# A change to a kernel

A Trainium2 kernel in raw Bass. Each change is traced through the code before it is run; then its result is given, and at the end why.

## The inputs

From the reference program:

~~~python
kernel_name = 'mk_flamingo_gated_d1_seqx_r4_45ef9e'
~~~

The reference program's inputs, by name, type and shape:

~~~text
x: float32 [4, 512, 512]
ctx_1024: float32 [4, 512, 256]
g_xattn: float32 [1]
g_ffn: float32 [1]
L0_xattn_in_proj_w: float32 [512, 256]
L0_xattn_conv_w: float32 [512, 1, 4]
L0_xattn_conv_b: float32 [512]
L0_xattn_x_proj_w: float32 [48, 512]
L0_xattn_dt_proj_w: float32 [512, 16]
L0_xattn_dt_proj_b: float32 [512]
L0_xattn_A_log: float32 [512, 16]
L0_xattn_D: float32 [512]
L0_ffn_w1: float32 [2048, 512]
L0_ffn_w2: float32 [2048, 512]
L0_ffn_w3: float32 [512, 2048]
~~~

## The kernel

This version passes the check below. Parts that the changes do not touch are left out, as marked.

~~~python
from contextlib import ExitStack
import concourse.bass as bass
from concourse import mybir
from concourse.alu_op_type import AluOpType as ALU
ACT = mybir.ActivationFunctionType
AX = mybir.AxisListType
F32 = mybir.dt.float32
BF16 = mybir.dt.bfloat16
F8 = mybir.dt.float8e4
F16 = mybir.dt.float16
P = 128
NB, L, DM = 4, 512, 512
DC = 256
NS, RANK = 16, 16
NE = DM // P
KC = DC // P
FF = 2048
KF = FF // P
NCH = FF // 512
TAPS = 4
WCOLS = DM * FF // P
GN = 2
STEPS = NS // GN
PER = NE * STEPS
ALL = NB * PER
NH = 6
LEAD = 4
MAGIC = 12582912.0
MAGIC16 = 1536.0
FRONT = {1: -1, 2: 8, 3: 17}
TOTAL = 19
PAIR = {2: 25, 3: 37, 4: 49, 5: 64, 6: 87, 7: 99}
ROWS = RANK + 2 * NS
WC = 2048
NW = 3 * WCOLS // WC
SPLIT = (2, 3)
HALF = L // 2
END = 13
SLOTS = ALL - LEAD + 1
TILE = (38, 44, 50, 56, 70, 76, 82, 88, 94, 100, 106, 112, 118, 124, 130, 136)
def tile_slot(i):
    return TILE[i]
BY_VECTOR = (14, 16, 25, 45, 49, 53, 62, 67, 68, 73, 77)
def c_by_vector(k):
    return k in BY_VECTOR
def split(k):
    return k // PER in SPLIT
# ... lines 48 to 56 left out
    def now(self):
        return self.sem, self.n
    def of(self, mark):
        return self.sem, self.at[mark] if self.known else self.at.get(mark, self.step)
def build(nc, book, x, ctx_t, in_w, xp_w, dt_w, weights, consts, out):
    u_dram = nc.dram_tensor("u_scratch", [NB, P, NE, L], F32).ap()
    xd_dram = nc.dram_tensor("xd_scratch", [NB, ROWS, L], F32).ap()
    with ExitStack() as ctx:
        def sb(name, shape, dt=F32):
            return ctx.enter_context(nc.sbuf_tensor(name, shape, dt))
        def sem(name):
            return ctx.enter_context(nc.semaphore(name))
        def line(name):
            return Line(sem("s_" + name), book, name)
        def loads(name):
            return Line(sem("d_" + name), book, name, 16)
# ... lines 73 to 85 left out
        dbank = [ctx.enter_context(nc.psum_tensor(f"da{i}", [P, GN, L], F32)) for i in range(2)]
        bank_y, bank_a, bank_b, bank_t = [ctx.enter_context(nc.psum_tensor(f"bank_{n}", [P, 512], F32))
# ... lines 88 to 157 left out
        PV, PA, PG = line("prep_vector"), line("prep_scalar"), line("prep_pool")
        FV, FA, FP = line("front_vector"), line("front_scalar"), line("front_tensor")
        GV, GA, GP = line("softplus_vector"), line("softplus_scalar"), line("dt_proj_tensor")
        HA = line("state_scalar")
        CV = line("vector_products")
        BV, BP = line("first_products"), line("first_rows_of_b")
        ZV, ZA, ZG, ZP = line("z_vector"), line("z_scalar"), line("z_pool"), line("z_tensor")
        WV, WA, WP = line("weight_vector"), line("weight_scalar"), line("weight_tensor")
        YV, YA = line("y_vector"), line("y_scalar")
        MV, MA, MP, MG = line("mlp_vector"), line("mlp_scalar"), line("mlp_tensor"), line("mlp_pool")
# ... lines 168 to 170 left out
        def where(k):
            return k // PER, k // STEPS % NE, k % STEPS
# ... lines 173 to 175 left out
        def quarters(of):
            return of.rearrange("p (n t) -> p n t", n=4)
        def flat(of):
            return of.rearrange("p a b -> p (a b)")
# ... lines 180 to 263 left out
        def dt_scalar(act, g):
            act.wait_ge(*GP.of(("dt", g)))
            ins = act.activation(dt2[g % 4], dt_bank(g)[:, :], ACT.Softplus)
            if g:
                GA.did(ins)
                ins = act.activation(dt_bank(g)[:, :], dt_bank(g)[:, :], ACT.Softplus)
            GA.did(ins, ("dt", g))
        def du_vector(v, g):
            v.wait_ge(*GA.of(("dt", g)))
            if g >= NE:
                v.wait_ge(*d_u[g // 2 % 2].of(g // 2))
                v.wait_ge(s_m1, m1_done(STEPS * (g - 3) - 1))
            GV.did(v.tensor_tensor(du2[g % 4], dt_bank(g)[:, :] if g else dt2[0], u2[g % 4], ALU.mult), ("du", g))
# ... lines 277 to 331 left out
            if 0 <= e < NE and (k - FRONT[b]) % 2 == 0:
                v.wait_ge(*FA.of(("th", b, e)))
                if e % 2 == 0 and b > 1:
                    v.wait_ge(*d_uw[e // 2].of(b - 1))
                FV.did(v.scalar_tensor_tensor(out=u_s[:, e, :], in0=conv_bank(e)[:, :], scalar=1.0, in1=vbuf[e % 2],
                                              op0=ALU.add, op1=ALU.mult), ("u", b, e))
        def front_tensor(pe, b, k):
            e, odd = (k - FRONT[b]) // 2, (k - FRONT[b]) % 2
            if 0 <= e < NE and not odd:
                if e == 0:
                    pe.wait_ge(*d_ctx[b % 2].of(b))
                if b == 1 and e == 1:
                    pe.wait_ge(*GV.of(("du", 2)))
                    pe.wait_ge(*BV.of(2))
                elif e >= 2:
                    pe.wait_ge(*FV.of(("u", b, e - 2)))
                elif b > 1:
                    pe.wait_ge(*FV.of(("u", b - 1, e + 2)))
                in_proj(pe, b, e, in_bank(b, e))
            if 0 <= e < NE and odd:
                conv_tensor(pe, b, e)
            if 0 <= e - 1 < NE and odd:
                x_proj(pe, b, e - 1)
        def row_statistics(v, i):
            b, t = i // NE, i % NE
            if t == 0:
                if b == 0:
                    v.wait_ge(*d_x.of(0))
                else:
                    v.wait_ge(*d_stage[(1, 2, 0)[b - 1]].of(("x", b)))
            rows = (xin[:, t, :], *(stage[n][:, t * L:(t + 1) * L] for n in (1, 2, 0)))[b]
            ZV.did(v.bn_stats(xbn[:, i % 4, :], rows), ("rows", i))
            if i:
                v.wait_ge(*ZV.of(("rows", i - 1)))
                ZV.did(v.bn_aggr(xmv[:, i - 1, :], xbn[:, (i - 1) % 4, :]))
            if i == 15:
                v.wait_ge(*ZV.of(("rows", i)))
                ZV.did(v.bn_aggr(xmv[:, i, :], xbn[:, i % 4, :]), "rows")
        def variance_scalar(act):
            act.wait_ge(*ZV.of("rows"))
            act.wait_ge(*PV.of("consts"))
            ZA.did(act.activation(rstd_h, xmv[:, :, 1], ACT.Identity, bias=eps), "var")
        def z_scales(act, b):
            n = slice(NE * b, NE * (b + 1))
            if b == 0:
                act.wait_ge(*ZG.of("rstd"))
                act.activation(rstd_h, rstd, ACT.Copy, scale=0.5)
            for i in range(NE * b, NE * (b + 1)):
                ins = act.activation(zmr[:, i:i + 1], xmv[:, i, 0:1], ACT.Copy, scale=rstd[:, i:i + 1])
            ZA.did(ins)
            act.wait_ge(*ZA.now())
            act.activation(zbias[:, n], zmr[:, n], ACT.Copy, scale=-1.0)
            ZA.did(act.activation(zbias_h[:, n], zmr[:, n], ACT.Copy, scale=-0.5), ("scales", b))
        def z_slot(i):
            return (26, 28, 30, 31, 36, 43, 48, 55, 69, 75, 81, 86, 98, 105, 111, 117)[i]
        def z_turn_slot(i):
            return (27, 29, 31, 32, 38, 44, 50, 56, 70, 76, 82, 88, 100, 106, 112, 119)[i]
        def z_turned_by(i):
            return i - NE if i < NE * (NB - 1) else i - NE + 1
        def z_turned_in(i):
            return i + NE if i < 2 * NE else i + NE - 1 if 2 * NE < i < 3 * NE + 1 else None
        def z_parts(i):
            b, q = i // NE, i % NE
            if b not in SPLIT:
                return [(slice(0, L), i, xin[:, q, :])]
            h, p = q // 2, q % 2
            return [(slice(HALF * j, HALF * (j + 1)), NE * b + 2 * p + j,
                     xin[:, 2 * p + j, HALF * h:HALF * (h + 1)]) for j in range(2)]
        def z_at(i):
            return xr if i < NE else gbuf[:, i % NE, :]
        def z_scalar(act, i):
            b, q = i // NE, i % NE
            if i == 0:
                act.wait_ge(*GV.of(("du", NE + 1)))
            elif b == 0:
                act.wait_ge(*ZP.of(("zt", i - 1)))
            else:
                if q == 0:
                    act.wait_ge(*d_x.of(b))
                act.wait_ge(*MA.of(("xr", i - NE)))
                if i == NE:
                    act.wait_ge(*GV.of(("du", NE)))
                else:
                    act.wait_ge(*MV.of(("g", z_turned_by(i) - 1, NCH - 1)))
            act.wait_ge(*ZA.of(("scales", b)))
            for part, n, rows in z_parts(i):
                act.activation(z_at(i)[:, part], rows, ACT.Identity, bias=zbias[:, n:n + 1], scale=rstd[:, n:n + 1])
                ins = act.activation((bank_a if b else bank_b)[:, part], rows, ACT.Tanh,
                                     bias=zbias_h[:, n:n + 1], scale=rstd_h[:, n:n + 1])
            ZA.did(ins, ("z", i))
        def z_vector(v, i):
            v.wait_ge(*ZA.of(("z", i)))
            ZV.did(v.scalar_tensor_tensor(out=z_at(i), in0=(bank_a if i >= NE else bank_b)[:, :], scalar=1.0,
                                          in1=z_at(i), op0=ALU.add, op1=ALU.mult), ("zz", i))
        def z_turn_tensor(pe, i):
            b, q = i // NE, i % NE
            pe.wait_ge(*ZV.of(("zz", i)))
            if i == 0:
                pe.wait_ge(*FA.of(("xd", NB - 1)))
            elif b == 0:
                pe.wait_ge(*YV.of(("p", i - 1)))
            else:
                pe.wait_ge(*MA.of(("xqT", z_turned_by(i))))
            for c in range(NE):
                mm = pe.transpose(bank_t[:, c * P:(c + 1) * P], z_at(i)[:, c * P:(c + 1) * P], ident[:, :])
            ZP.did(mm, ("zt", i))
        def z_turn_scalar(act, i):
            act.wait_ge(*ZP.of(("zt", i)))
            if i == NE:
                act.wait_ge(*WV.of("gx"))
            ZA.did(act.activation(gbuf[:, i % NE, :], bank_t[:, :], ACT.Identity, scale=gx_h), ("gT", i))
        def columns(of, q):
            return of[:, :, q * P:(q + 1) * P]
# ... lines 445 to 456 left out
        def gate(v, g):
            b, q = g // NE, g % NE
            v.wait_ge(s_sum, STEPS * (g + 1))
            v.wait_ge(*ZA.of(("gT", g)))
            YV.did(v.tensor_tensor(bank_y[:, :], bank_y[:, :], gbuf[:, q, :], ALU.mult))
            if b in SPLIT:
                h, p = q // 2, q % 2
                if p == 0:
                    for t in (2 * h, 2 * h + 1):
                        v.wait_ge(*d_out[t].of(NE * (b - 2) + t))
                v.wait_ge(*YV.now())
                to, rows = [of[:, 2 * h:2 * h + 2, 2 * p * P:2 * (p + 1) * P].rearrange("p c (j d) -> p j c d", j=2)
                            for of in (x2[b % 2], xin)]
                YV.did(v.tensor_tensor(to, bank_y[:, :].rearrange("p (j c d) -> p j c d", j=2, c=2), rows, ALU.add),
                       ("y", g))
                return
            if g == NE:
                v.wait_ge(*WA.of(("sign", NW - 1)))
            v.wait_ge(*YV.now())
            YV.did(v.tensor_tensor(columns(x2[b % 2], q), by_rows(bank_y[:, :]), columns(xin, q), ALU.add), ("y", g))
# ... lines 477 to 547 left out
        def m1_done(k):
            return k - 1
        def times_b(g_, k):
            b, q, s = where(k)
            g = k // STEPS
            if k >= NH:
                g_.wait_ge(s_sum, k - NH + 1)
            if s == 0 or k == 2:
                g_.wait_ge(*GV.of(("du", g)))
            if split(k):
                b, h, q, n = where_split(k)
                t = slice(HALF * h, HALF * (h + 1))
                if h == 0 and q == 0:
                    g_.wait_ge(*d_bb[n // GN].of(b))
                    g_.wait_ge(*d_bb[n // GN + 1].of(b))
                ins = g_.tensor_tensor(quarters(flat(hh[k % NH])),
                                       du2[g % 4][:, HALF * (q % 2):HALF * (q % 2 + 1)].unsqueeze(1).to_broadcast(
                                           [P, 4, HALF]), bb[:, n:n + 4, t], ALU.mult)
            else:
                if q == (1 if b == 0 and s < 2 else 0):
                    g_.wait_ge(*d_bb[s].of(b))
                ins = g_.tensor_tensor(hh[k % NH][:, :, :], du2[g % 4].unsqueeze(1).to_broadcast([P, GN, L]),
                                       bb[:, s * GN:(s + 1) * GN, :], ALU.mult)
            ins.then_inc(s_m1, 1)
        def exp(act, k, parts=(0, 1)):
            b, q, s = where(k)
            g = k // STEPS
            if 0 in parts:
                if k < 2:
                    act.wait_ge(*PV.of("zeros"))
                elif c_by_vector(k - 2):
                    act.wait_ge(*CV.of(k - 2))
                    if split(k - 2) and where_split(k - 2)[1] == 0:
                        act.wait_ge(*HA.of(k - 2))
                else:
                    act.wait_ge(s_scan, k - 1)
                if k == 0:
                    act.wait_ge(*PV.of("a_neg"))
                if s == 0 and g < NE:
                    act.wait_ge(*GA.of(("dt", g)))
            if split(k):
                b, h, q, n = where_split(k)
                da = quarters(flat(dbank[k % 2]))
                if 0 in parts and (k % PER < 2 or h == 0 and c_by_vector(k - 2)):
                    act.activation(da[:, :, 0], zero4[:, :], ACT.Copy)
                first = 1 - h
                for j in [2 * part + i for part in parts for i in range(2)]:
                    ins = act.activation(da[:, j, first:HALF],
                                         dt2[g % 4][:, HALF * (q % 2) + first:HALF * (q % 2 + 1)], ACT.Exp,
                                         scale=a_neg[:, q, n + j:n + j + 1])
            else:
                if 0 in parts and c_by_vector(k - 2):
                    act.activation(dbank[k % 2][:, :, 0], heads[:, :], ACT.Copy)
                for j in parts:
                    ins = act.activation(dbank[k % 2][:, j, 1:L], dt2[g % 4][:, 1:L], ACT.Exp,
                                         scale=a_neg[:, q, s * GN + j:s * GN + j + 1])
            if 1 in parts:
                ins.then_inc(s_exp, 1)
# ... lines 606 to 653 left out
        def times_c(g_, k):
            b, q, s = where(k)
            g_.wait_ge(s_scan, k + 1)
            if split(k):
                b, h, q, n = where_split(k)
                t = slice(HALF * h, HALF * (h + 1))
                if h == 0:
                    g_.wait_ge(*HA.of(k))
                    if q == 0:
                        g_.wait_ge(*d_cc[n // GN].of(b))
                        g_.wait_ge(*d_cc[n // GN + 1].of(b))
                ins = g_.tensor_tensor(quarters(flat(hh[k % NH])), quarters(flat(hh[k % NH])), cc[:, n:n + 4, t],
                                       ALU.mult)
            else:
                if q == 0:
                    g_.wait_ge(*d_cc[s].of(b))
                ins = g_.tensor_tensor(hh[k % NH][:, :, :], hh[k % NH][:, :, :], cc[:, s * GN:(s + 1) * GN, :],
                                       ALU.mult)
            ins.then_inc(s_m2, 1)
# ... lines 673 to 712 left out
        LAST = NB * NE - 1
# ... lines 714 to 755 left out
        def cfac_pool(g_, i, n):
            t = i % NE
            g_.wait_ge(*MA.of(("v1", i)))
            MG.did(g_.tensor_tensor(cfac[:, t:t + n], v1[:, t:t + n], nhalf[:, 0:n], ALU.pow), ("cfac", i))
# ... lines 760 to 898 left out
        def peak_vector(v, i, half):
            v.wait_ge(*MV.of(("h", i, 2 * half + 1)))
            MV.did(v.tensor_reduce(amh[:, half:half + 1], h_at(i)[:, 2 * half:2 * half + 2, :].rearrange(
                "p a b -> p (a b)"), AX.X, ALU.max, apply_absolute_value=True), ("peak", i, half))
        def v2_at(i):
            return ssv[:, 2:3] if at_end(i) else ssv[:, 1:2]
        def scales_vector(v, i, part):
            t = i % NE
            if part == 0:
                v.wait_ge(*MV.of(("peak", i, NCH - 1 if at_end(i) else 1)))
                if at_end(i):
                    MV.did(v.tensor_scalar(am1, amh[:, 0:1], amh[:, 1:2], amh[:, 2:3], ALU.max, ALU.max))
                else:
                    MV.did(v.tensor_scalar(am1, amh[:, 0:1], amh[:, 1:2], None, ALU.max))
                v.wait_ge(*MV.now())
                MV.did(v.reciprocal(ram1, am1))
            if part == 1:
                v.wait_ge(*MG.of(("rh", i)))
                v.wait_ge(*MV.now())
                MV.did(v.tensor_scalar(rk_most, rh, kk[:, t:t + 1], 127e5, ALU.mult, ALU.mult))
                MV.did(v.tensor_scalar(rk_am, rh, kk[:, t:t + 1], am1, ALU.mult, ALU.mult))
                v.wait_ge(*MV.now())
                MV.did(v.tensor_scalar(csh, ram1, 127.0, rk_most, ALU.mult, ALU.min), ("csh", i))
                MV.did(v.tensor_scalar(fin[i % 2], rk_am, 1e-5, g3d, ALU.max, ALU.mult), ("fin", i))
                v.wait_ge(*MV.now())
        def hq_scalar(act, i, half):
            if half == 0:
                act.wait_ge(*MV.of(("csh", i)))
            h = h_at(i)[:, 2 * half:2 * half + 2, :].rearrange("p a b -> p (a b)")
            MA.did(act.activation(h16_at(i, half), h, ACT.Identity, bias=magic16, scale=csh), ("hq", i, half))
        def rh_pool(g_, i):
            g_.wait_ge(*MA.of(("v2", i)))
            MG.did(g_.tensor_tensor(rh, v2_at(i), nhalf[:, 0:1], ALU.pow), ("rh", i))
# ... lines 932 to 943 left out
        def ht_tensor(pe, i, r):
            if i == LAST:
                pe.wait_ge(*(MA if r < 2 else MG).of(("hq", i, r)))
                if r == 0:
                    pe.wait_ge(*turned_by(i - 1, 0).of(("hqT", i - 1, 0)))
                elif r == 1:
                    pe.wait_ge(*MA.of(("xqT", i)))
                elif r == 2:
                    pe.wait_ge(*turned_by(i - 1, 1).of(("hqT", i - 1, 1)))
                else:
                    pe.wait_ge(*MA.of(("th", i, 3)))
            else:
                pe.wait_ge(*(MG if at_end(i) or i == END - 1 and r else MA).of(("hq", i, r)))
                if i >= END:
                    pe.wait_ge(*turned_by(i - 1, r).of(("hqT", i - 1, r)))
                elif i == END - 1:
                    if r:
                        pe.wait_ge(s_scan, ALL)
                    else:
                        pe.wait_ge(*MA.of(("xqT", i + 1)))
                elif r:
                    pe.wait_ge(*MA.of(("hqT", i, 0)))
                elif i == NE - 1:
                    pe.wait_ge(*MV.of(("out", i - 1)))
                elif z_turned_in(i + 1) is not None:
                    pe.wait_ge(*ZA.of(("gT", z_turned_in(i + 1))))
                else:
                    pe.wait_ge(*MA.of(("xqT", i + 1)))
            n, rows = hq_part(i, r)
            for j in range(n):
                mm = pe.transpose(half_words(bank_h(i, r))[:, j * P:(j + 1) * P], rows[:, j * P:(j + 1) * P], ident16[:, :])
            MP.did(mm, ("hT", i, r))
# ... lines 976 to 981 left out
        def hqt_scalar(act, i, r):
            act.wait_ge(*MP.of(("hT", i, r)))
            if r == 0 and i:
                act.wait_ge(*MP.of(("o", i - 1)))
            to, rows = hqt_part(i, r)
            MA.did(act.activation(to, rows, ACT.Identity, bias=nmagic16), ("hqT", i, r))
# ... lines 988 to 1013 left out
        TILES = range(NB * NE)
        TURNS = [(0, NE, PER), (NE, NE, 2 * PER), (2 * NE, 2, 2 * PER + 16), (2 * NE + 2, 2, 3 * PER),
# ... lines 1016 to 1018 left out
        with nc.Block() as block:
# ... lines 1020 to 1126 left out
                            elif i == 4:
                                sp.wait_ge(*FP.of(("in", NB - 1, NE - 1)))
                            elif i == 6:
                                sp.wait_ge(*FP.of(("conv", NB - 1, NE - 1)))
                            elif i == 7:
                                sp.wait_ge(*FV.of(("u", NB - 1, NE - 1)))
                            else:
                                sp.wait_ge(*WA.of(("sign", before)))
                            load_stage(round_stage(i), weight_part(i), ("round", i))
                    for b in range(1, NB):
                        for s in range(STEPS):
                            if k == last_use(b - 1, s) - LEAD + 1:
                                load_bb(b, s)
                            if k == last_use(b - 1, s) + 1:
                                load_cc(b, s)
                        if k == PER * b + 1:
                            sp.wait_ge(*x_done(NE * b - 1))
                            d_x.did(sp.dma_start(xin[:, :, :], x_rows(b)), b)
                    for i in range(END - 1):
                        if k == turned(i) + 3:
                            store_out(i)
                for i in range(END - 1, NB * NE):
                    store_out(i)
                for t in range(NE):
                    sp.wait_ge(*d_out[t].of(NE * (NB - 1) + t))
            @block.gpsimd
            def _(g_):
                for e in range(NE):
                    g_.memset(xpad0[e][:, 0:3], 0.0)
                for i in range(2):
                    ins = g_.memset(xpad[i][:, 0:3], 0.0)
                PG.did(ins, "xpad")
                g_.memset(xdt[:, :], 1.0)
                PG.did(g_.memset(xd[:, :], 1.0), "ones_row")
                PG.did(g_.memset(ident[:, :], 0.0))
                g_.wait_ge(*PG.now())
                PG.did(g_.affine_select(out=ident[:, :], in_=ident[:, :], compare_op=ALU.not_equal, fill=1.0,
                                        base=0, pattern=[[-1, P]], channel_multiplier=1), "ident")
                PG.did(g_.memset(ones[:, :], 1.0), "ones")
                for k in range(2, LEAD):
                    times_b(g_, k)
                for k in range(0, 38):
                    for first, n, done in TURNS:
                        if k == done + 4:
                            cfac_pool(g_, first, n)
                    if k < ALL and not c_by_vector(k):
                        times_c(g_, k)
                    if k + LEAD < ALL:
                        times_b(g_, k + LEAD)
                    if k == 10:
                        g_.wait_ge(*ZA.of("var"))
                        g_.wait_ge(*PV.of("consts"))
                        ZG.did(g_.tensor_tensor(rstd, rstd_h, nhalf, ALU.pow), "rstd")
                for k in range(38, 80):
                    if k < ALL and not c_by_vector(k):
                        times_c(g_, k)
                    for i in range(END):
                        if k == tile_slot(i) + 7:
                            rh_pool(g_, i)
                    if k + LEAD < ALL:
                        times_b(g_, k + LEAD)
                    for first, n, done in TURNS:
                        if k == done + 4:
                            cfac_pool(g_, first, n)
                for k in range(80, SLOTS):
                    for i in range(END):
                        if k == tile_slot(i) + 7:
                            rh_pool(g_, i)
                    if k < ALL and not c_by_vector(k):
                        times_c(g_, k)
                    for first, n, done in TURNS:
                        if k == done + 4:
                            cfac_pool(g_, first, n)
                    if k + LEAD < ALL:
                        times_b(g_, k + LEAD)
                times_c(g_, 125)
                rh_pool(g_, 12)
                times_c(g_, 126)
                times_c(g_, 127)
                hq_pool(g_, 12, 1)
                cfac_pool(g_, 14, 1)
                cfac_pool(g_, 15, 1)
                rh_pool(g_, 13)
                hq_pool(g_, 13, 0)
                hq_pool(g_, 13, 1)
                rh_pool(g_, 14)
                hq_pool(g_, 14, 0)
                hq_pool(g_, 14, 1)
                rh_pool(g_, 15)
                hq_last(g_, MG, 15, 2)
                hq_last(g_, MG, 15, 3)
            @block.scalar
            def _(act):
                act.wait_ge(*d_const.of("all"))
                PA.did(act.activation(a_neg, a_neg, ACT.Exp), "a")
                PA.did(act.activation(gates, gates, ACT.Tanh), "gates")
                act.preload_act_table_set("silu_and_others")
                first_front_scalar(act)
                act.preload_act_table_set("softplus")
                x_dbl_scalar(act, 0)
                dt_scalar(act, 0)
                exp(act, 0)
                exp(act, 1)
                dt_scalar(act, 1)
                dt_scalar(act, 2)
                dt_scalar(act, 3)
                exp(act, 2)
                exp(act, 3)
                for k in range(0, 38):
                    if k + LEAD - 2 < ALL:
                        keep_state(act, k + LEAD - 2)
                    for i in range(NW):
                        if k == round_slot(i) and rounded_by_scalar(i):
                            weight_round_scalar(act, i)
                    if k + LEAD < ALL:
                        exp(act, k + LEAD)
                    if k % STEPS == 0 and 0 < k <= PER:
                        y_keep(act, k // STEPS - 1)
                    for first, n, done in TURNS:
                        if k == done + 3:
                            center_scalar(act, first, n)
                    for b in (1, 2, 3):
                        front_scalar(act, b, k)
                    if k == 9:
                        variance_scalar(act)
                    for i in range(NW):
                        if k == sign_slot(i):
                            weight_sign(act, i)
                    for b in (1, 2, 3):
                        if k == FRONT[b] + 9:
                            x_dbl_scalar(act, b)
                    for n in PAIR:
                        if k == PAIR[n]:
                            dt_scalar(act, 2 * n)
                            dt_scalar(act, 2 * n + 1)
                    for i in range(END + 1):
                        if k == tile_slot(i) - 2:
                            xr_scalar(act, i)
                    for b in range(NB):
                        if k == (13, 34, 66, 94)[b]:
                            z_scales(act, b)
                    for i in TILES:
                        if k == z_slot(i):
                            z_scalar(act, i)
                    for i in range(END + 1):
                        if k == tile_slot(i) - 1:
                            xqt_scalar(act, i)
                    for first, n, done in TURNS:
                        if k == done + 5:
                            rows_scalar(act, first, min(n, END - first))
                            if first + n > END:
                                rows_scalar(act, END, 1)
                    for i in range(0, NW, 2):
                        if k == sum_slot(i):
                            weight_sum(act, i)
                for k in range(38, 80):
                    for i in range(END):
                        c = k - tile_slot(i) - 1
                        if 0 <= c < NCH:
                            tanh_scalar(act, i, c)
                    if k + LEAD - 2 < ALL:
                        keep_state(act, k + LEAD - 2)
                    for i in range(END - 1):
                        if k == tile_slot(i) + 9:
                            hqt_scalar(act, i, 1)
                    if k + LEAD < ALL:
                        exp(act, k + LEAD)
                    for i in range(END - 1):
                        if k == tile_slot(i) + 8:
                            hqt_scalar(act, i, 0)
                    for first, n, done in TURNS:
                        if k == done + 3:
                            center_scalar(act, first, n)
                    for i in range(END + 1):
                        if k == tile_slot(i) - 2:
                            xr_scalar(act, i)
                    for n in PAIR:
                        if k == PAIR[n]:
                            dt_scalar(act, 2 * n)
                            dt_scalar(act, 2 * n + 1)
                    for i in range(END):
                        if k == tile_slot(i) + 7:
                            hq_scalar(act, i, 0)
                            hq_scalar(act, i, 1)
                    for i in range(END):
                        if k == tile_slot(i) + 2 or k == tile_slot(i) + 4:
                            square_scalar(act, i, k - tile_slot(i) - 1)
                    for b in range(NB):
                        if k == (13, 34, 66, 94)[b]:
                            z_scales(act, b)
                    for i in TILES:
                        if i >= NE and k == z_turn_slot(i):
                            z_turn_scalar(act, i)
                    for i in range(END + 1):
                        if k == tile_slot(i) - 1:
                            xqt_scalar(act, i)
                    for i in TILES:
                        if k == z_slot(i):
                            z_scalar(act, i)
                    for first, n, done in TURNS:
                        if k == done + 5:
                            rows_scalar(act, first, min(n, END - first))
                            if first + n > END:
                                rows_scalar(act, END, 1)
                for k in range(80, SLOTS):
                    for first, n, done in TURNS:
                        if k == done + 3:
                            center_scalar(act, first, n)
                    for i in range(END):
                        c = k - tile_slot(i) - 1
                        if 0 <= c < NCH:
                            tanh_scalar(act, i, c)
                    if k + LEAD < ALL:
                        exp(act, k + LEAD)
                    if k + LEAD - 2 < ALL:
                        keep_state(act, k + LEAD - 2)
                    for i in range(END + 1):
                        if k == tile_slot(i) - 2:
                            xr_scalar(act, i)
                    for n in PAIR:
                        if k == PAIR[n]:
                            dt_scalar(act, 2 * n)
                            dt_scalar(act, 2 * n + 1)
                    for i in range(END):
                        if k == tile_slot(i) + 7:
                            hq_scalar(act, i, 0)
                            hq_scalar(act, i, 1)
                    for i in range(END - 1):
                        if k == tile_slot(i) + 9:
                            hqt_scalar(act, i, 1)
                    for i in range(END - 1):
                        if k == tile_slot(i) + 8:
                            hqt_scalar(act, i, 0)
                    for first, n, done in TURNS:
                        if k == done + 5:
                            rows_scalar(act, first, min(n, END - first))
                            if first + n > END:
                                rows_scalar(act, END, 1)
                    for i in range(END):
                        if k == tile_slot(i) + 2 or k == tile_slot(i) + 4:
                            square_scalar(act, i, k - tile_slot(i) - 1)
                    for i in range(END + 1):
                        if k == tile_slot(i) - 1:
                            xqt_scalar(act, i)
                    for i in TILES:
                        if k == z_slot(i):
                            z_scalar(act, i)
                    for i in TILES:
                        if i >= NE and k == z_turn_slot(i):
                            z_turn_scalar(act, i)
                    for b in range(NB):
                        if k == (13, 34, 66, 94)[b]:
                            z_scales(act, b)
                act.preload_act_table_set("silu_and_others")
                tanh_scalar(act, 13, 0)
                hq_scalar(act, 12, 0)
                tanh_scalar(act, 13, 1)
                hqt_scalar(act, 12, 0)
                tanh_scalar(act, 13, 2)
                center_scalar(act, 14, 1)
                center_scalar(act, 15, 1)
                rows_scalar(act, 14, 1)
                xr_scalar(act, 14)
                tanh_scalar(act, 13, 3)
                xqt_scalar(act, 14)
                square_end(act, 13, 1)
                square_end(act, 13, 2)
                square_end(act, 13, 3)
                tanh_scalar(act, 14, 0)
                tanh_scalar(act, 14, 1)
                hqt_scalar(act, 13, 0)
                xr_scalar(act, 15)
                rows_scalar(act, 15, 1)
                tanh_scalar(act, 14, 2)
                xqt_scalar(act, 15)
                hqt_scalar(act, 13, 1)
                tanh_scalar(act, 14, 3)
                square_end(act, 14, 1)
                square_end(act, 14, 2)
                square_end(act, 14, 3)
                tanh_scalar(act, 15, 0)
                tanh_scalar(act, 15, 1)
                tanh_scalar(act, 15, 2)
                square_end(act, 15, 1)
                hqt_scalar(act, 14, 0)
                tanh_scalar(act, 15, 3)
                square_end(act, 15, 2)
                square_end(act, 15, 3)
# ... lines 1415 to 1419 left out
            def _(pe):
                pe.wait_ge(*PV.of("spare"))
                warm(pe, 2, bank_y)
                pe.wait_ge(*d_w[0].of("all"))
                for e in range(NE):
                    if e == 1:
                        pe.wait_ge(*d_w[1].of("all"))
                    if e >= 2:
                        pe.wait_ge(*FA.of(("ev", 0, e - 2)))
                    in_proj(pe, 0, e, (bank_a, bank_b)[e % 2])
                pe.wait_ge(*d_in.of("all"))
                for e in range(NE):
                    if e == 0:
                        front_tensor(pe, 1, FRONT[1])
                    if e == 2:
                        warm(pe, 1, bank_b)
                    x_proj(pe, 0, e)
                dt_proj(pe, 0)
                for n in range(2 * GN):
                    spread_tensor(pe, n)
                for g in range(1, NE):
                    dt_proj(pe, g)
                for k in range(0, 38):
                    for i in range(END + 1):
                        if k == tile_slot(i) - 1:
                            xt_tensor(pe, i)
                    if 0 <= k - 1 < ALL:
                        sums(pe, k - 1)
                    for n in PAIR:
                        if k == PAIR[n]:
                            dt_proj(pe, 2 * n)
                            dt_proj(pe, 2 * n + 1)
                    for b in (1, 2, 3):
                        front_tensor(pe, b, k)
                    if k == TOTAL:
                        pe.wait_ge(*PG.of("ones"))
                        weight_total(pe)
                    for i in TILES:
                        if k == z_turn_slot(i):
                            z_turn_tensor(pe, i)
                for k in range(38, 80):
                    if 0 <= k - 1 < ALL:
                        sums(pe, k - 1)
                    for i in range(END + 1):
                        if k == tile_slot(i) - 1:
                            xt_tensor(pe, i)
                    for i in range(END - 1):
                        if k == tile_slot(i) + 9:
                            ht_tensor(pe, i, 1)
                    for i in range(END - 1):
                        if k == tile_slot(i) + 10:
                            out_tensor(pe, i, (0, 1))
                    for i in TILES:
                        if k == z_turn_slot(i):
                            z_turn_tensor(pe, i)
                    for i in range(END - 1):
                        if k == tile_slot(i) + 8:
                            ht_tensor(pe, i, 0)
                    for n in PAIR:
                        if k == PAIR[n]:
                            dt_proj(pe, 2 * n)
                            dt_proj(pe, 2 * n + 1)
                    for i in range(END + 1):
                        c = k - tile_slot(i)
                        if 0 <= c < NCH:
                            a_tensor(pe, i, c)
                    for i in range(END - 1):
                        if k == tile_slot(i) + 10:
                            out_tensor(pe, i, (2, 3))
                    for i in range(END + 1):
                        c = k - tile_slot(i)
                        if 0 <= c < NCH:
                            b_tensor(pe, i, c)
                for k in range(80, SLOTS):
                    if 0 <= k - 1 < ALL:
                        sums(pe, k - 1)
                    for n in PAIR:
                        if k == PAIR[n]:
                            dt_proj(pe, 2 * n)
                            dt_proj(pe, 2 * n + 1)
                    for i in range(END - 1):
                        if k == tile_slot(i) + 9:
                            ht_tensor(pe, i, 1)
                    for i in range(END - 1):
                        if k == tile_slot(i) + 8:
                            ht_tensor(pe, i, 0)
                    for i in range(END - 1):
                        if k == tile_slot(i) + 10:
                            out_tensor(pe, i, (0, 1))
                    for i in range(END + 1):
                        if k == tile_slot(i) - 1:
                            xt_tensor(pe, i)
                    for i in TILES:
                        if k == z_turn_slot(i):
                            z_turn_tensor(pe, i)
                    for i in range(END + 1):
                        c = k - tile_slot(i)
                        if 0 <= c < NCH:
                            a_tensor(pe, i, c)
                    for i in range(END - 1):
                        if k == tile_slot(i) + 10:
                            out_tensor(pe, i, (2, 3))
                    for i in range(END + 1):
                        c = k - tile_slot(i)
                        if 0 <= c < NCH:
                            b_tensor(pe, i, c)
                sums(pe, 125)
                sums(pe, 124)
                ab_tensor(pe, 13, 1)
                sums(pe, 126)
                sums(pe, 127)
                ht_tensor(pe, 12, 0)
                ab_tensor(pe, 13, 2)
                ab_tensor(pe, 13, 3)
                ht_tensor(pe, 12, 1)
                out_tensor(pe, 12, (0, 1))
                xt_tensor(pe, 14)
                out_tensor(pe, 12, (2, 3))
                ab_tensor(pe, 14, 0)
                ab_tensor(pe, 14, 1)
                ht_tensor(pe, 13, 0)
                ab_tensor(pe, 14, 2)
                xt_tensor(pe, 15)
                ht_tensor(pe, 13, 1)
                ab_tensor(pe, 14, 3)
                ab_tensor(pe, 15, 0)
                ab_tensor(pe, 15, 1)
                out_tensor(pe, 13)
                ab_tensor(pe, 15, 2)
                ht_tensor(pe, 14, 0)
                ab_tensor(pe, 15, 3)
                ht_tensor(pe, 14, 1)
                out_tensor(pe, 14)
                ht_tensor(pe, 15, 2)
                ht_tensor(pe, 15, 0)
                ht_tensor(pe, 15, 1)
                ht_tensor(pe, 15, 3)
                out_tensor(pe, 15, (0, 2, 1, 3))
            @block.vector
            def _(v):
                PV.did(v.memset(spare[:, :], 0.5), "spare")
# ... lines 1561 to 1585 left out
                        PV.did(v.tensor_scalar(diag_w[:, e, j, :], ident[:, :], cw[:, e, j:j + 1], None, ALU.mult),
                               "diag_w")
                first_front_vector(v)
                for n in range(2 * GN):
                    at = RANK + n
                    PV.did(v.tensor_copy(pick[:, n, :], ident[:, at:at + 1].to_broadcast([P, P])), "pick")
                for e in (2, 3):
                    for j in range(TAPS):
                        PV.did(v.tensor_scalar(diag_w[:, e, j, :], ident[:, :], cw[:, e, j:j + 1], None, ALU.mult),
                               "diag_w")
                du_vector(v, 0)
                for k in range(2):
                    first_products(v, GN * k)
                    first_products(v, GN * k + 1)
                    scan(v, k)
                for g in range(1, NE):
                    du_vector(v, g)
                scan(v, 2)
                for k in range(0, 38):
                    if k + LEAD - 1 < ALL:
                        scan(v, k + LEAD - 1)
                    if k + LEAD - 1 < ALL and c_by_vector(k + LEAD - 1):
                        times_c_vector(v, k + LEAD - 1)
                    for i in range(16):
                        if k == 1 + i // 3:
                            row_statistics(v, i)
                    for b in (1, 2, 3):
                        front_vector(v, b, k)
                    for first, n, done in TURNS:
                        if k == done + 2:
                            for i in range(first, first + n):
                                stats_vector(v, i)
                            for i in range(first, first + n):
                                aggr_vector(v, i)
                    for i in range(NW):
                        if k == round_slot(i) and not rounded_by_scalar(i):
                            weight_round(v, i, k + LEAD)
                    for i in range(NE):
                        if k == z_turn_slot(i):
                            y_first(v, i)
                    for i in TILES:
                        if k == z_slot(i):
                            z_vector(v, i)
                    for first, n, done in TURNS:
                        if k == done + 3:
                            rows_vector(v, first, n)
                    if k == TOTAL:
                        weight_mean(v)
                    for i in range(1, NW, 2):
                        if k == sum_slot(i):
                            weight_sum_vector(v, i)
                    for n in PAIR:
                        if k == PAIR[n]:
                            du_vector(v, 2 * n)
                            du_vector(v, 2 * n + 1)
                for k in range(38, 80):
                    for i in range(END):
                        if k == tile_slot(i) + 7:
                            scales_vector(v, i, 1)
                    for i in range(END):
                        c = k - tile_slot(i) - 1
                        if 0 <= c < NCH:
                            gated_vector(v, i, c)
                    if k % STEPS == 0 and PER < k <= ALL:
                        gate(v, k // STEPS - 1)
                    if k + LEAD - 1 < ALL:
                        scan(v, k + LEAD - 1)
                    if k + LEAD - 1 < ALL and c_by_vector(k + LEAD - 1):
                        times_c_vector(v, k + LEAD - 1)
                    for first, n, done in TURNS:
                        if k == done + 3:
                            rows_vector(v, first, n)
                    for i in range(END):
                        if k == tile_slot(i) + 5:
                            scales_vector(v, i, 0)
                    for first, n, done in TURNS:
                        if k == done + 2:
                            for i in range(first, first + n):
                                stats_vector(v, i)
                            for i in range(first, first + n):
                                aggr_vector(v, i)
                    for i in range(END):
                        if k == tile_slot(i) + 4:
                            peak_vector(v, i, 1)
                    for i in range(END - 1):
                        if k == tile_slot(i) + 10:
                            out_vector(v, i)
                    for i in TILES:
                        if k == z_slot(i):
                            z_vector(v, i)
                    for n in PAIR:
                        if k == PAIR[n]:
                            du_vector(v, 2 * n)
                            du_vector(v, 2 * n + 1)
                    for i in range(END):
                        if k == tile_slot(i) + 2:
                            peak_vector(v, i, 0)
                for k in range(80, SLOTS):
                    for i in range(END):
                        if k == tile_slot(i) + 7:
                            scales_vector(v, i, 1)
                    if k % STEPS == 0 and PER < k <= ALL:
                        gate(v, k // STEPS - 1)
                    for first, n, done in TURNS:
                        if k == done + 2:
                            for i in range(first, first + n):
                                stats_vector(v, i)
                            for i in range(first, first + n):
                                aggr_vector(v, i)
                    for i in range(END):
                        c = k - tile_slot(i) - 1
                        if 0 <= c < NCH:
                            gated_vector(v, i, c)
                    if k + LEAD - 1 < ALL:
                        scan(v, k + LEAD - 1)
                    for i in range(END):
                        if k == tile_slot(i) + 5:
                            scales_vector(v, i, 0)
                    for first, n, done in TURNS:
                        if k == done + 3:
                            rows_vector(v, first, n)
                    for i in range(END):
                        if k == tile_slot(i) + 4:
                            peak_vector(v, i, 1)
                    for i in range(END):
                        if k == tile_slot(i) + 2:
                            peak_vector(v, i, 0)
                    for i in range(END - 1):
                        if k == tile_slot(i) + 10:
                            out_vector(v, i)
                    for i in TILES:
                        if k == z_slot(i):
                            z_vector(v, i)
                    for n in PAIR:
                        if k == PAIR[n]:
                            du_vector(v, 2 * n)
                            du_vector(v, 2 * n + 1)
                    if k + LEAD - 1 < ALL and c_by_vector(k + LEAD - 1):
                        times_c_vector(v, k + LEAD - 1)
                scales_vector(v, 12, 1)
                gated_vector(v, 13, 0)
                gated_vector(v, 13, 1)
                gate(v, 15)
                stats_vector(v, 14)
                aggr_vector(v, 14)
                gated_vector(v, 13, 2)
                stats_vector(v, 15)
                aggr_vector(v, 15)
                rows_vector(v, 14, 1)
                hqt_vector(v, 12, 1)
                peak_end(v, 13, 1)
                gated_vector(v, 13, 3)
                peak_end(v, 13, 2)
                peak_end(v, 13, 3)
                scales_vector(v, 13, 0)
                scales_vector(v, 13, 1)
# ... lines 1742 to 1767 left out
def kernel(**inputs):
# ... lines 1769 to 1771 left out
    def blocks(a, n):
        return np.ascontiguousarray(a.reshape(n, P, -1).transpose(1, 0, 2).reshape(P, -1))
# ... lines 1774 to 1792 left out
    for known in (False, True):
        book["known"] = known
        nc = bacc.Bacc("TRN2", target_bir_lowering=False, num_devices=1)
        args = [nc.dram_tensor(n, list(a.shape), F32, kind="ExternalInput").ap() for n, a in arrays.items()]
        out = nc.dram_tensor("out", [NB, L, DM], F32, kind="ExternalOutput").ap()
# ... lines 1798 to 1801 left out
~~~

## The check

Each version is built for the chip and then run in the instruction-level simulator with its race detector on. The run must end, and the outputs must be finite and agree with the reference within bounds. A version can fail by a data race, a semaphore race, a deadlock, NaN or inf, wrong values, a read of memory that it has not written, or a refusal by the build. The simulator fills memory that was never written with NaN and refuses most reads of bytes that still belong to an earlier tile.

## Change 1, to the kernel above

~~~diff
--- before.py
+++ after.py
@@ -1180,8 +1180,8 @@
                 for k in range(38, 80):
                     if k < ALL and not c_by_vector(k):
                         times_c(g_, k)
-                    for i in range(END):
-                        if k == tile_slot(i) + 7:
+                    for i in range(END - 1):
+                        if k == tile_slot(i) + 5:
                             rh_pool(g_, i)
                     if k + LEAD < ALL:
                         times_b(g_, k + LEAD)
@@ -1189,8 +1189,8 @@
                         if k == done + 4:
                             cfac_pool(g_, first, n)
                 for k in range(80, SLOTS):
-                    for i in range(END):
-                        if k == tile_slot(i) + 7:
+                    for i in range(END - 1):
+                        if k == tile_slot(i) + 5:
                             rh_pool(g_, i)
                     if k < ALL and not c_by_vector(k):
                         times_c(g_, k)
@@ -1292,7 +1292,7 @@
                     if k + LEAD < ALL:
                         exp(act, k + LEAD)
                     for i in range(END - 1):
-                        if k == tile_slot(i) + 8:
+                        if k == tile_slot(i) + 7:
                             hqt_scalar(act, i, 0)
                     for first, n, done in TURNS:
                         if k == done + 3:
@@ -1304,8 +1304,8 @@
                         if k == PAIR[n]:
                             dt_scalar(act, 2 * n)
                             dt_scalar(act, 2 * n + 1)
-                    for i in range(END):
-                        if k == tile_slot(i) + 7:
+                    for i in range(END - 1):
+                        if k == tile_slot(i) + 6:
                             hq_scalar(act, i, 0)
                             hq_scalar(act, i, 1)
                     for i in range(END):
@@ -1347,15 +1347,15 @@
                         if k == PAIR[n]:
                             dt_scalar(act, 2 * n)
                             dt_scalar(act, 2 * n + 1)
-                    for i in range(END):
-                        if k == tile_slot(i) + 7:
+                    for i in range(END - 1):
+                        if k == tile_slot(i) + 6:
                             hq_scalar(act, i, 0)
                             hq_scalar(act, i, 1)
                     for i in range(END - 1):
                         if k == tile_slot(i) + 9:
                             hqt_scalar(act, i, 1)
                     for i in range(END - 1):
-                        if k == tile_slot(i) + 8:
+                        if k == tile_slot(i) + 7:
                             hqt_scalar(act, i, 0)
                     for first, n, done in TURNS:
                         if k == done + 5:
@@ -1473,7 +1473,7 @@
                         if k == z_turn_slot(i):
                             z_turn_tensor(pe, i)
                     for i in range(END - 1):
-                        if k == tile_slot(i) + 8:
+                        if k == tile_slot(i) + 7:
                             ht_tensor(pe, i, 0)
                     for n in PAIR:
                         if k == PAIR[n]:
@@ -1501,7 +1501,7 @@
                         if k == tile_slot(i) + 9:
                             ht_tensor(pe, i, 1)
                     for i in range(END - 1):
-                        if k == tile_slot(i) + 8:
+                        if k == tile_slot(i) + 7:
                             ht_tensor(pe, i, 0)
                     for i in range(END - 1):
                         if k == tile_slot(i) + 10:
@@ -1639,8 +1639,8 @@
                             du_vector(v, 2 * n)
                             du_vector(v, 2 * n + 1)
                 for k in range(38, 80):
-                    for i in range(END):
-                        if k == tile_slot(i) + 7:
+                    for i in range(END - 1):
+                        if k == tile_slot(i) + 6:
                             scales_vector(v, i, 1)
                     for i in range(END):
                         c = k - tile_slot(i) - 1
@@ -1681,8 +1681,8 @@
                         if k == tile_slot(i) + 2:
                             peak_vector(v, i, 0)
                 for k in range(80, SLOTS):
-                    for i in range(END):
-                        if k == tile_slot(i) + 7:
+                    for i in range(END - 1):
+                        if k == tile_slot(i) + 6:
                             scales_vector(v, i, 1)
                     if k % STEPS == 0 and PER < k <= ALL:
                         gate(v, k // STEPS - 1)
~~~

### Trace

1. The hunks, in order.
   - Pool, slots 38..79: `rh_pool` moves from `tile_slot(i) + 7` to `+ 5`, for i in `range(END - 1)`. It touches `rh`, `ssv` and lines MA and MG.
   - Pool, slots 80..124: the same move.
   - Scalar, 38..79: `hqt_scalar(i, 0)` moves from +8 to +7. It touches the half-0 transpose bank and lines MP and MA.
   - Scalar, 38..79: both `hq_scalar` calls move from +7 to +6. They touch `csh`, `h16_at` and lines MV and MA.
   - Scalar, 80..124: the same moves of `hq_scalar` and `hqt_scalar(i, 0)`.
   - Tensor, 38..79: `ht_tensor(i, 0)` moves from +8 to +7.
   - Tensor, 80..124: the same move.
   - Vector, 38..79 and 80..124: `scales_vector(i, 1)` moves from +7 to +6. It touches `rk_most`, `rk_am`, `csh` and `fin[i % 2]`.

2. The ranges come first. END = 13, `SLOTS = ALL - LEAD + 1` = 128 - 4 + 1 = 125, so the last slot is 124. Tile 12 has slot 118, and 118 + 7 = 125 was never reached by the old loops. With +5 or +6 it would be reached at 123 or 124. The new `range(END - 1)` stops at i = 11, and the tail still holds `rh_pool(g_, 12)`, `scales_vector(v, 12, 1)` and `hq_scalar(act, 12, 0)`. No call is doubled or lost. The split at 80 is also clean. Tile 4 (slot 70) has its moved calls at 75, 76 and 77, and tile 5 (slot 76) has them at 81, 82 and 83.

3. Pool: can `rh_pool` at +5 be met? It has `g_.wait_ge(*MA.of(("v2", i)))`. The body that records "v2" is left out, in `mean_square`. The printed `square_scalar` calls sit at +2 and +4 on the scalar queue, before slot +5. Scalar slot T+4 has `exp(T + 8)`, which needs scan T+6 or its product. That scan is issued in vector slot T+3 from the `times_b` of pool slot T+2, ahead of the moved wait. No loop shows here. `rh` is one buffer. Tile i+1 writes it at T+11, and tile i reads it in vector slot T+6. Between those, MA's "v2" of i+1 comes after `hq_scalar(i)`, which waited for "csh" of i. This closes.

4. Vector: part 1 at +6 follows part 0 at +5 in program order, and it waits for MG "rh" plus `v.wait_ge(*MV.now())`, which covers `am1` and `ram1`. `fin[i % 2]` was last used for tile i-2, whose `out_vector` stands at T(i-2)+10 = T(i)-2 for a spacing of 6. This is earlier on the same queue.

5. Scalar: `hq_scalar(i, 0)` at +6 waits for MV ("csh", i), produced first thing in vector slot +6. `hqt_scalar(i, 0)` at +7 waits for MP ("hT", i, 0) and, for i > 0, MP ("o", i-1). `out_tensor(i-1)` is at T(i-1)+10 = T(i)+4, before T(i)+7. For tile 4 the gap is 14, so it is earlier still. The bytes behind `hqt_part` are left out, but the "o" wait precedes the write.

6. Tensor: `ht_tensor(i, 0)` at +7 has a second wait that depends on i. For i below 12, other than 3, with r = 0, it is
   `elif z_turned_in(i + 1) is not None: pe.wait_ge(*ZA.of(("gT", z_turned_in(i + 1))))`.
   Is the matching `z_turn_tensor` always ahead of it on the tensor queue? The producer of "gT" is `z_turn_scalar`, which starts with `act.wait_ge(*ZP.of(("zt", i)))`, and "zt" is recorded by `z_turn_tensor` at `z_turn_slot(i)`.
   - i = 0: `z_turned_in(1)` = 5, turn slot 44. The new ht slot is 45, so the turn is earlier.
   - i = 1: turn 6 at slot 50, ht at 51. Earlier.
   - i = 2: turn 7 at 56, ht at 57. Earlier.
   - i = 3: the wait is for MV ("out", 2), vector slot 60. The ht is at 63.
   - i = 4: turn 9 at 76, ht at 77. Earlier.
   - i = 5: turn 10 at 82, ht at 83. Earlier.
   - i = 6: turn 11 at 88, ht at 89. Earlier.
   - i = 7: `z_turned_in(8)` is None, so the wait is for MA ("xqT", 8), slot 93. The ht is at 95.
   - i = 8: `z_turned_in(9)` = 12, slot 100, ht at 101. Earlier.
   - i = 9: turn 13 at 106, ht at 107. Earlier.
   - i = 10: turn 14 at 112, ht at 113. Earlier.
   - i = 11: `z_turned_in(12)`: 8 < 12 < 13 holds, so 12 + 4 - 1 = 15. `z_turn_slot(15)` = 119, and the ht slot is 112 + 7 = 119. They share a slot.

7. In slot 119 the place inside the loop body decides. The tensor loop `for k in range(80, SLOTS)` runs, in order: `sums`, `dt_proj`, `ht_tensor(.., 1)`, `ht_tensor(.., 0)`, `out_tensor (0, 1)`, `xt_tensor`, then
   `if k == z_turn_slot(i): z_turn_tensor(pe, i)`.
   So `ht_tensor(pe, 11, 0)` is issued before `z_turn_tensor(pe, 15)`. At the old +8 it stood in slot 120, after it.

8. Could the ZA wait be met some other way? `of` gives the recorded count for a mark, and the two builds with `known` False and True exist so that a later mark has its number. ZA's increments in the printed code are "var", the `z_scales` pairs, "z" and "gT". `z_scales(3)` is at 94 and `z_scalar(15)` at 117, both before the "gT" of 15 in scalar slot 119. The count at "gT" 15 therefore includes its own increment, and no later printed ZA increment exists. The scalar engine cannot reach that count until `z_turn_scalar(15)` passes ZP ("zt", 15). That is the last ZP mark, recorded only by `mm` in `z_turn_tensor(15)`.

9. The cycle is: tensor queue at `ht_tensor(11, 0)` waits for ZA "gT" 15; scalar `z_turn_scalar(15)` waits for ZP "zt" 15; `z_turn_tensor(15)` stands behind the blocked wait on the tensor queue. TensorE's queue can pull only weight loads forward, and the Trainium skill's TensorE page keeps matmuls in program order. A transpose is a matmul with transpose mode on, so it does not overtake. The branch test `i == END - 1` is false for 11 and `at_end(11)` affects only which line carries "hq", so the branch of step 6 is the one taken.

10. The other places hold no earlier failure in printed lines. For tiles 0..10 the bank handover is the same chain as before, with the turn in slot T+6 and the transpose in T+7. `z_turn_tensor` for the next tile waits for MA "xqT", and the omitted `xt_tensor` waits are not touched.

11. Weighing: the circular wait in slot 119 holds on every schedule, since it follows from queue order alone. A race would need an unprinted line, and all moved reads keep their semaphore waits. Forecast: the run stops with the tensor and scalar engines waiting on each other, a deadlock.

Verdict before the run: it deadlocks (chance of passing: 3 in 100).

### Result

The version deadlocked.

~~~text
DeadlockException: Deadlock detected!
simulate(): machine quiescent with 33 timeline(s) still parked — deadlock:
  core 0 I-2370: parked on SemWait { wait: SyncWait { sync_type: semaphore, id: 171, ant_name: Some("s_mlp_tensor"), wait_mode: sem_ge_imm, wait_value: Some(145), wait_reg: None }, receive_overhead_ns: 4 }
  core 0 I-324: parked on SemWait { wait: SyncWait { sync_type: semaphore, id: 169, ant_name: Some("s_mlp_vector"), wait_mode: sem_ge_imm, wait_value: Some(280), wait_reg: None }, receive_overhead_ns: 0 }
  core 0 I-5036: parked on SemWait { wait: SyncWait { sync_type: semaphore, id: 161, ant_name: Some("s_z_scalar"), wait_mode: sem_ge_imm, wait_value: Some(37), wait_reg: None }, receive_overhead_ns: 29 }
  core 0 I-6925: parked on SemWait { wait: SyncWait { sync_type: semaphore, id: 145, ant_name: Some("s_sum"), wait_mode: sem_ge_imm, wait_value: Some(120), wait_reg: None }, receive_overhead_ns: 11 }
[cut]
~~~

## Trying a fix

Steps 6 to 9 found it: `s_z_scalar` 37 is "gT" 15 (1 + 8 + 16 + 12 increments). `s_mlp_tensor` 145 is likely "hT" of (11, 0): `hqt_scalar(11, 0)` also precedes `z_turn_scalar(15)` in slot 119. `s_sum` 120 is `gate` 14. Turning in 118 cures both queues.

~~~diff
--- before.py
+++ after.py
@@ -386,5 +386,5 @@
             return (26, 28, 30, 31, 36, 43, 48, 55, 69, 75, 81, 86, 98, 105, 111, 117)[i]
         def z_turn_slot(i):
-            return (27, 29, 31, 32, 38, 44, 50, 56, 70, 76, 82, 88, 100, 106, 112, 119)[i]
+            return (27, 29, 31, 32, 38, 44, 50, 56, 70, 76, 82, 88, 100, 106, 112, 118)[i]
         def z_turned_by(i):
             return i - NE if i < NE * (NB - 1) else i - NE + 1
~~~

Tile 15 is then turned one slot before `ht_tensor(11, 0)` and `hqt_scalar(11, 0)`, as the turn of tile 14 stands before those of tile 10. Its inputs, "zz" 15 and "xqT" 12, come from slot 117, and no wait is removed. The risk is an unprinted wait around tile 12 in slot 118, or a race in left-out lines that the deadlock hid. The matching pattern of earlier tiles makes a pass likely. Chance of passing: 87 in 100.

The patched version passed the check.

The pass confirms that turning tile 15 in slot 118 cures the circular wait on both queues; a chip did not run it. All moved calls keep their new slots and no wait is added or loosened. Given up: `a_tensor(pe, 12, 0)` of slot 118 now queues behind that turn. Moving the turn blocks ahead of `ht_tensor(pe, i, 0)` and `hqt_scalar(act, i, 0)` in the loops from 80 would be another cure; it was not run. The reading of `s_mlp_tensor` rests on left-out lines.

## Why change 1 failed

A wait is met only if its producer is not queued behind it, directly or through another engine. Each queue's order comes from the code; the Trainium skill's PSUM page has matmuls run in program order and ScalarE as strict FIFO. Before the change, both calls for tile 11 stood at +8, in slot 120, after both halves of the turn. A chip (not run) would hang too.

The trace in hindsight. The forecast was right. Steps 6 and 7 decided it.

Step 9 is false in "scalar `z_turn_scalar(15)` waits for ZP": in slot 119 the scalar queue first meets `hqt_scalar(act, 11, 0)`, which waits for MP "hT" 11. Two inversions existed, and the trace saw one. Swapping only the tensor blocks would have left the scalar one.

Step 10 is false in "For tiles 0..10", "with the turn in slot T+6": tile 3 waits for MV "out" 2, and tile 7 for MA "xqT" 8.

Steps 3 and 5 leaned on left-out bodies, and step 8's purpose for the two builds was a guess.

To carry over. When a call is moved to an earlier slot, compare its slot with that of the producer behind each of its waits for every tile, the irregular last ones included. Where the slots are equal, read the order inside the loop body on each engine of the chain.
